# A change to a kernel

A Trainium2 kernel in raw Bass. Each change is traced through the code before it is run; then its result is given, and at the end why.

## The inputs

The reference program's inputs, by name, type and shape:

~~~text
x: float32 [32, 512, 256]
adj: int32 [32, 512, 512]
L0_gnn_W: float32 [256, 256]
L0_gnn_a: float32 [512, 1]
L1_gnn_W: float32 [256, 256]
L1_gnn_a: float32 [1, 512]
L2_gnn_w_rel1: float32 [2, 256, 256]
L2_gnn_w_root1: float32 [256, 256]
L2_gnn_b1: float32 [256]
L2_gnn_w_rel2: float32 [2, 256, 256]
L2_gnn_w_root2: float32 [256, 256]
L2_gnn_b2: float32 [256]
L3_gnn_W: float32 [256, 256]
L3_gnn_a: float32 [512, 1]
~~~

## The kernel

This version passes the check below. Parts that the changes do not touch are left out, as marked.

~~~python
from contextlib import ExitStack
import concourse.bass as bass
from concourse import mybir
F32 = mybir.dt.float32
F32R = mybir.dt.float32r
BF16 = mybir.dt.bfloat16
I32 = mybir.dt.int32
ALU = mybir.AluOpType
ACT = mybir.ActivationFunctionType
P = 128
SLOTS = 2
MASKED = -(2.0 ** 53)
SLOPE = 0.2
EPS = 1e-5
# ... lines 15 to 21 stand in the diff
        assert next(program, "over") == "over"
def build(nc, x, adj, gat_w, gat_a, conv_rel, conv_root, conv_bias, out):
    B, N, D = x.shape
    T = N // P
    K = D // P
    ROUNDS = B // SLOTS
    WS = D + 2
    DMA = 16
    ctx = ExitStack()
    with ctx:
        def sb(name, shape, dt=F32):
            return ctx.enter_context(nc.sbuf_tensor(name, shape, dt))
        def slots(name, shape, dt=F32):
            return [sb(f"{name}_{s}", shape, dt) for s in range(SLOTS)]
# ... lines 36 to 40 left out
        kind = slots("kind", [P, T, N], BF16)
        pen = slots("pen", [P, T, N], BF16)
        pen_turned = slots("pen_turned", [P, T, N], BF16)
        edge = slots("edge", [P, T, N], F32R)
        xs = slots("xs", [P, T, D])
        h = slots("h", [P, T, D])
        h_hi = slots("h_hi", [P, T, D], F32R)
        h_lo = slots("h_lo", [P, T, D], F32R)
        ht_hi = slots("ht_hi", [P, K, N], F32R)
        ht_lo = slots("ht_lo", [P, K, N], F32R)
        score = slots("score", [P, T, N])
        prob = slots("prob", [P, T, N])
        turned_prob = slots("turned_prob", [P, T, N])
        sum_hi = slots("sum_hi", [P, K, N], F32R)
        sum_lo = slots("sum_lo", [P, K, N], F32R)
        result = [score[s][:, :, D:2 * D] for s in range(SLOTS)]
        stats = slots("stats", [P, T, 6])
# ... lines 58 to 65 stand in the diff
        row_sum = slots("row_sum", [P, T])
        inv_sum = slots("inv_sum", [P, T])
        degree = slots("degree", [P, T])
        inv_degree = slots("inv_degree", [P, T])
        wg_hi = [sb(f"wg_hi_{i}", [P, K, WS], F32R) for i in range(3)]
        wg_lo = [sb(f"wg_lo_{i}", [P, K, WS], F32R) for i in range(3)]
# ... lines 72 to 75 left out
        wa = sb("wa", [P, 3, K, 2])
        ident = sb("ident", [P, P])
        ident16 = sb("ident16", [P, P], BF16)
# ... lines 79 to 89 stand in the diff
        wa_done = sem("wa_done")
        w_hi_done = sem("w_hi_done")
        weights_ready = sem("weights_ready")
        def sems_of(**events_per_graph):
            return [sems(name) for name in events_per_graph]
# ... lines 95 to 113 stand in the diff
            for i, (lh, ll, rh, rl) in enumerate(pairs):
                pe.matmul(acc, lh, rh, start=(first and i == 0), stop=False)
                pe.matmul(acc, lh, rl, start=False, stop=False)
                mm = pe.matmul(acc, ll, rh, start=False, stop=(last_stop and i == len(pairs) - 1))
            return mm
# ... lines 119 to 127 left out
        def _(sp):
# ... lines 129 to 140 left out
            for i, w in enumerate((gat_w[0], gat_w[1], gat_w[2], conv_root[0], conv_rel[0][1],
                                   conv_root[1], conv_rel[1][1])):
                sp.dma_start(raw(i), w.rearrange("(k p) o -> p k o", p=P)).then_inc(weights_in, DMA)
            for i, a in enumerate(gat_a):
                sp.dma_start(vectors[:, i, :], a.rearrange("(q a) b -> q (a b)", q=1).to_broadcast([P, 2 * D]))\
                    .then_inc(weights_in, DMA)
            for c in range(2):
                sp.dma_start(bias_raw[:, c, :], conv_bias[c].rearrange("(q d) -> q d", q=1))\
                    .then_inc(weights_in, DMA)
# ... lines 150 to 158 left out
            for s in range(SLOTS):
# ... lines 160 to 214 stand in the diff
                        pool.wait_ge(relu_ready[s], 4 * n + t + 1)
                        pool.tensor_tensor(xs[s][:, t, :], xs[s][:, t, :], score[s][:, t, 0:D], ALU.add)\
                            .then_inc(x_ready[s], 1)
                    elif what == "out" and layer == 3:
                        pool.wait_ge(elu_ready[s], 6 * n + 2 + t + 1)
                        pool.tensor_tensor(result[s][:, t, :], xs[s][:, t, :], score[s][:, t, 0:D], ALU.add)\
# ... lines 221 to 268 stand in the diff
                for what, t in BACK_STEPS[layer]:
                    e = 12 * n + 4 * g + t + 1
# ... lines 271 to 279 stand in the diff
                                       bias=neg_max[s][:, t:t + 1], accum_out=row_sum[s][:, t:t + 1])\
# ... lines 281 to 307 stand in the diff
                    act.activation(score[s][:, half, :], ps[s][:, half, :], ACT.Copy).then_inc(root_ready[s], 1)
                    yield
# ... lines 310 to 323 stand in the diff
            dve.wait_ge(w1_turned, 1)
            dve.tensor_copy(raw(W1), ps[0][:, 0:K, 0:D]).then_inc(wa_done, 1)
# ... lines 326 to 342 left out
            for hi, _, full in splits:
                dve.tensor_copy(hi, full).then_inc(w_hi_done, 1)
            dve.wait_ge(w_hi_done, len(splits))
# ... lines 346 to 368 stand in the diff
                own = 1 if layer == 3 else 0
                if layer == 0:
# ... lines 371 to 380 stand in the diff
                    dve.wait_ge(pent_ps[s], n + 1)
                    dve.wait_ge(q_ready[s], 12 * n + 4)
# ... lines 383 to 397 stand in the diff
                own = 1 if layer == 3 else 0
                penalties = pen_turned if layer == 3 else pen
                for what, t in BACK_STEPS[layer]:
# ... lines 401 to 407 stand in the diff
                                dve.wait_ge(pen_ready[s], 2 * n + g + 1)
# ... lines 409 to 415 stand in the diff
                        dve.memset(settled[:], 0.0)
                        dve.tensor_tensor_reduce(score[s][:, t, :], prob[s][:, t, :], penalties[s][:, t, :],
                                                 -1.0, -LOWEST, ALU.add, ALU.min, neg_max[s][:, t:t + 1])\
                            .then_inc(q_ready[s], 1)
                    elif what == "copy":
                        dve.wait_ge(p_ready[s], e)
                        dve.reciprocal(inv_sum[s][:, t:t + 1], row_sum[s][:, t:t + 1]).then_inc(inv_ready[s], 1)
                        if layer == 3:
                            dve.wait_ge(wh_ready[s], 3 * n + g + 1)
                            dve.wait_ge(inv_ready[s], e)
                            dve.tensor_scalar(h[s][:, t, :], h[s][:, t, :], inv_sum[s][:, t:t + 1], None, ALU.mult)\
                                .then_inc(scaled_ready[s], 1)
# ... lines 428 to 434 stand in the diff
                        y = score[s][:, t, 0:D]
# ... lines 436 to 555 stand in the diff
                            pe.wait_ge(scaled_ready[s], 4 * n + 4)
                            pe.wait_ge(p_ready[s], 12 * n + 4 * g + 4)
                        else:
                            pe.wait_ge(pt_ready[s], 8 * n + 4 * g + t + 1)
                        for j in range(T):
                            if layer == 3:
# ... lines 562 to 588 stand in the diff
                        acc = ps[s][:, half, i * D:(i + 1) * D]
                        split3(pe, acc, [(ht_hi[s][:, k, cols], ht_lo[s][:, k, cols],
# ... lines 591 to 593 left out
                        mm = pe.matmul(acc, ones_row[:], bias_lo[:, c, :], start=False, stop=True)
                    mm.then_inc(root_ps[s], 1)
# ... lines 596 to 604 stand in the diff
                                           start=(i == 0 and t == 0), stop=(i == 1 and t == T - 1))
                    mm.then_inc(agg_ps[s], 1)
# ... lines 607 to 615 stand in the diff
                        mm = split3(pe, ps[s][:, 2 + half, i * D:(i + 1) * D],
                                    [(sum_hi[s][:, k, cols], sum_lo[s][:, k, cols],
                                      wc_hi[2 * c + 1][:, k, :], wc_lo[2 * c + 1][:, k, :]) for k in range(K)])
# ... lines 619 to 626 stand in the diff
def kernel(**inputs):
# ... lines 628 to 643 left out
~~~

## The check

Each version is built for the chip and then run in the instruction-level simulator with its race detector on. The run must end, and the outputs must be finite and agree with the reference within bounds. A version can fail by a data race, a semaphore race, a deadlock, NaN or inf, wrong values, a read of memory that it has not written, or a refusal by the build. The simulator fills memory that was never written with NaN and refuses most reads of bytes that still belong to an earlier tile.

## Change 1, to the kernel above

~~~diff
--- before.py
+++ after.py
@@ -15,7 +15,7 @@
 LOWEST = -3.0e38
 GAT_OF_LAYER = {0: 0, 1: 1, 3: 2}
 def interleave(*programs):
-    turns = sorted(((i + 0.5) / steps, which) for which, (_, steps) in enumerate(programs) for i in range(steps))
+    turns = sorted((at, which) for which, (_, times) in enumerate(programs) for at in times)
     for _, which in turns:
         next(programs[which][0])
     for program, _ in programs:
@@ -58,8 +58,6 @@
         mean_var = slots("mean_var", [P, T, 2])
         var_eps = slots("var_eps", [P, T])
         rstd = slots("rstd", [P, T])
-        mean_rstd = slots("mean_rstd", [P, T])
-        neg_mean_rstd = slots("neg_mean_rstd", [P, T])
         sd = slots("sd", [P, T, 2])
         own_slope = slots("own_slope", [P, T])
         neg_max = slots("neg_max", [P, T])
@@ -79,11 +77,14 @@
         ones_row = sb("ones_row", [1, P], F32R)
         ones_col = sb("ones_col", [P, 2], F32R)
         settled = sb("settled", [P, 1])
-        eps_t = sb("eps_t", [P, T])
         half_t = sb("half_t", [P, T])
-        zero_t = sb("zero_t", [P, T])
         ps = [ctx.enter_context(nc.psum_tensor(f"ps_{s}", [P, T, 512], F32)) for s in range(SLOTS)]
         assert T == 4 and K == 2 and D == 256 and N == 512
+        BANK = (3, 0, 1, 2)
+        def other(s):
+            return turned_prob[s][:, T - 1, :]
+        def turned(s, half):
+            return ps[s][:, half, :].rearrange("p (k n) -> p k n", k=K)
         weights_in = sem("weights_in")
         consts = sem("consts")
         w1_turned = sem("w1_turned")
@@ -95,19 +96,21 @@
         x_in, adj_in, out_stored, kind_ready, pen_ready, edge_ready = sems_of(
             x_in=DMA, adj_in=DMA, out_stored=DMA, kind_ready=1, pen_ready=2, edge_ready=1)
         pent_ps, pent_ready, deg_ps, deg_ready, stats_ready, mv_ready = sems_of(
-            pent_ps=1, pent_ready=1, deg_ps=1, deg_ready=2, stats_ready=4, mv_ready=4)
-        ln_step, h_ready, ht_ps, hth_ready, htl_ready, wh_ps = sems_of(
-            ln_step=16, h_ready=16, ht_ps=5, hth_ready=5, htl_ready=5, wh_ps=3)
-        sd_ready, wh_ready, own_slope_ready, bc_ps, slope_ready, leaky_ready = sems_of(
-            sd_ready=3, wh_ready=3, own_slope_ready=3, bc_ps=3, slope_ready=12, leaky_ready=12)
-        q_ready, p_ready, inv_ready, scaled_ready, pt_ps, pt_ready = sems_of(
-            q_ready=12, p_ready=12, inv_ready=12, scaled_ready=4, pt_ps=8, pt_ready=8)
-        att_ps, relu_ready, elu_exp, elu_clamped, elu_ready, x_ready = sems_of(
-            att_ps=12, relu_ready=4, elu_exp=4, elu_clamped=8, elu_ready=6, x_ready=16)
-        hh_ready, hl_ready, agg_ps, agh_ready, agl_ready, root_ps = sems_of(
-            hh_ready=2, hl_ready=2, agg_ps=4, agh_ready=4, agl_ready=4, root_ps=4)
-        root_ready, rel_ps, u_ready, ce_ready, h1_ready = sems_of(
-            root_ready=4, rel_ps=4, u_ready=4, ce_ready=4, h1_ready=2)
+            pent_ps=1, pent_ready=1, deg_ps=1, deg_ready=2, stats_ready=8, mv_ready=8)
+        eps_ready, rstd_ready, xn_ready, ht_ps, hth_ready, htl_ready = sems_of(
+            eps_ready=8, rstd_ready=8, xn_ready=16, ht_ps=10, hth_ready=10, htl_ready=10)
+        sd_ps, sd_ready, own_slope_ready, other_ps, other_ready, wh_ps = sems_of(
+            sd_ps=3, sd_ready=3, own_slope_ready=3, other_ps=3, other_ready=3, wh_ps=3)
+        wh_ready, slope_ready, leaky_ready, q_ready, p_ready, inv_ready = sems_of(
+            wh_ready=3, slope_ready=12, leaky_ready=12, q_ready=12, p_ready=12, inv_ready=12)
+        scaled_ready, pt_ps, pt_ready, att_ps, relu_ready, elu_exp = sems_of(
+            scaled_ready=4, pt_ps=8, pt_ready=8, att_ps=12, relu_ready=4, elu_exp=4)
+        elu_clamped, elu_ready, x_ready, hh_ready, hl_ready, agg_ps = sems_of(
+            elu_clamped=8, elu_ready=6, x_ready=16, hh_ready=4, hl_ready=4, agg_ps=4)
+        agh_ready, agl_ready, root_ps, root_ready, rel_ps, u_ready = sems_of(
+            agh_ready=4, agl_ready=4, root_ps=4, root_ready=4, rel_ps=4, u_ready=4)
+        ce_ready, h1_ready = sems_of(
+            ce_ready=4, h1_ready=4)
         def first(n):
             return isinstance(n, int) and n == 0
         def split3(pe, acc, pairs, last_stop=True, first=True):
@@ -160,55 +163,67 @@
                 store(s, ROUNDS - 1)
             for s in range(SLOTS):
                 sp.wait_ge(out_stored[s], DMA * ROUNDS)
-        ROWS = "s0 s1 e0 s2 e1 c0 s3 e2 c1 p0 e3 c2 p1 o0 c3 p2 o1 p3 o2 o3"
-        COLUMNS = "s0 s1 e0 s2 e1 c0 s3 e2 c1 e3 c2 c3 p0 p1 o0 p2 o1 p3 o2 o3"
-        WORDS = dict(s="score", e="exp", c="copy", p="product", o="out")
-        BACK_STEPS = {layer: [(WORDS[w[0]], int(w[1])) for w in (COLUMNS if layer == 3 else ROWS).split()]
+        WORDS = dict(s="score", e="exp", c="copy", p="product", o="out", w="weights", v="values")
+        PLAN = {
+            "front": [0.0, 1.5, 3.0, 4.0, 5.0, 6.5],
+            "rows": dict(s0=0.0, s1=1.5, w0=1.6, e0=2.0, s2=3.0, e1=3.5, v0=4.0, c0=4.2, s3=4.5, e2=5.0, c1=5.5,
+                         p0=5.7, e3=6.5, c2=7.0, p1=7.2, o0=8.0, c3=8.2, p2=8.7, o1=9.5, p3=10.2, o2=11.0, o3=12.5),
+            "columns": dict(s0=0.0, s1=1.5, w0=1.6, e0=2.0, s2=3.0, e1=3.5, v0=4.0, c0=4.2, s3=4.5, e2=5.0, c1=5.5,
+                            e3=6.5, c2=6.7, c3=7.0, p0=7.5, p1=9.0, o0=9.2, p2=10.5, o1=10.7, p3=12.0, o2=12.2,
+                            o3=14.0),
+            "norm": [0.0, 1.5],
+            "conv": [0.0, 1.0, 2.0, 3.5, 5.0, 6.7, 8.5, 10.0, 11.3, 12.6],
+        }
+        LASTS = dict(front=8.0, rows=13.5, columns=15.0, norm=3.0, conv=14.0)
+        BACK_STEPS = {layer: [(WORDS[w[0]], int(w[1])) for w in PLAN["columns" if layer == 3 else "rows"]]
                       for layer in (0, 1, 3)}
-        FRONT, BACK, CONV = 5, 20, 11
-        BEHIND = 3
-        def run(eng, front, back, conv):
-            def segment(i, s, n):
-                return [(front(s, 0, n), FRONT), (back(s, 0, n), BACK), (front(s, 1, n), FRONT),
-                        (back(s, 1, n), BACK), (conv(s, 0, n), CONV), (conv(s, 1, n), CONV),
-                        (front(s, 3, n), FRONT), (back(s, 3, n), BACK)][i]
-            for i in range(8):
-                interleave(segment(i, 0, 0), *([segment(i + BEHIND - 8, 1, 0)] if i + BEHIND >= 8 else []))
+        KINDS = ["front", "rows", "front", "rows", "norm", "conv", "conv", "front", "columns"]
+        STARTS = [sum(LASTS[kind] for kind in KINDS[:i]) for i in range(len(KINDS) + 1)]
+        HALFWAY = 4
+        def times(i, offset):
+            plan = PLAN[KINDS[i]]
+            return [STARTS[i] + offset + at for at in (plan.values() if isinstance(plan, dict) else plan)]
+        def run(eng, front, back, norm, conv):
+            def segments(which, s, n, offset):
+                every = [lambda: front(s, 0, n), lambda: back(s, 0, n), lambda: front(s, 1, n),
+                         lambda: back(s, 1, n), lambda: norm(s, n), lambda: conv(s, 0, n), lambda: conv(s, 1, n),
+                         lambda: front(s, 3, n), lambda: back(s, 3, n)]
+                return [(every[i](), times(i, offset)) for i in which]
+            late, early = range(HALFWAY, len(KINDS)), range(HALFWAY)
+            whole = range(len(KINDS))
+            second = STARTS[-1] - STARTS[HALFWAY]
+            interleave(*segments(whole, 0, 0, 0), *segments(early, 1, 0, second))
             with eng.Fori(1, ROUNDS) as n:
-                for i in range(8):
-                    j = i + BEHIND
-                    interleave(segment(i, 0, n), segment(j - 8, 1, n) if j >= 8 else segment(j, 1, n - 1))
-            for j in range(BEHIND, 8):
-                interleave(segment(j, 1, ROUNDS - 1))
+                interleave(*segments(late, 1, n - 1, -STARTS[HALFWAY]), *segments(whole, 0, n, 0),
+                           *segments(early, 1, n, second))
+            interleave(*segments(late, 1, ROUNDS - 1, 0))
         @block.gpsimd
         def _(pool):
             pool.memset(ident[:], 0.0).then_inc(consts, 1)
             pool.memset(ident16[:], 0.0).then_inc(consts, 1)
             pool.memset(ones_row[:].bitcast(F32), 1.0).then_inc(consts, 1)
             pool.memset(ones_col[:].bitcast(F32), 1.0).then_inc(consts, 1)
-            pool.memset(eps_t[:], EPS).then_inc(consts, 1)
             pool.memset(half_t[:], -0.5).then_inc(consts, 1)
-            pool.memset(zero_t[:], 0.0).then_inc(consts, 1)
-            pool.wait_ge(consts, 7)
+            pool.wait_ge(consts, 5)
             for m in (ident, ident16):
                 pool.affine_select(out=m[:], in_=m[:], compare_op=ALU.not_equal, fill=1.0, base=0,
                                    pattern=[[-1, P]], channel_multiplier=1).then_inc(consts, 1)
-            def layernorm_columns(s, layer, n):
-                k = 4 * layer
-                pool.wait_ge(mv_ready[s], 4 * n + layer + 1)
-                pool.tensor_tensor(var_eps[s][:], mean_var[s][:, :, 1], eps_t[:], ALU.add).then_inc(ln_step[s], 1)
-                pool.wait_ge(ln_step[s], 16 * n + k + 1)
-                pool.tensor_tensor(rstd[s][:], var_eps[s][:], half_t[:], ALU.pow).then_inc(ln_step[s], 1)
-                pool.wait_ge(ln_step[s], 16 * n + k + 2)
-                pool.tensor_tensor(mean_rstd[s][:], mean_var[s][:, :, 0], rstd[s][:], ALU.mult)\
-                    .then_inc(ln_step[s], 1)
-                pool.wait_ge(ln_step[s], 16 * n + k + 3)
-                pool.tensor_tensor(neg_mean_rstd[s][:], zero_t[:], mean_rstd[s][:], ALU.subtract)\
-                    .then_inc(ln_step[s], 1)
+            def rstd_of(s, layer, half, n):
+                two = slice(2 * half, 2 * half + 2)
+                pool.wait_ge(eps_ready[s], 8 * n + 2 * layer + half + 1)
+                pool.tensor_tensor(rstd[s][:, two], var_eps[s][:, two], half_t[:, two], ALU.pow)\
+                    .then_inc(rstd_ready[s], 1)
             def front(s, layer, n):
-                layernorm_columns(s, layer, n)
-                for _ in range(FRONT):
-                    yield
+                rstd_of(s, layer, 0, n)
+                yield
+                rstd_of(s, layer, 1, n)
+                for _ in PLAN["front"][1:]:
+                    yield
+            def norm(s, n):
+                rstd_of(s, 2, 0, n)
+                yield
+                rstd_of(s, 2, 1, n)
+                yield
             def back(s, layer, n):
                 for what, t in BACK_STEPS[layer]:
                     if what == "out" and layer == 0:
@@ -221,48 +236,48 @@
                             .then_inc(x_ready[s], 1)
                     yield
             def conv(s, c, n):
-                if c == 0:
-                    layernorm_columns(s, 2, n)
-                pool.wait_ge(hh_ready[s], 2 * n + c + 1)
-                pool.tensor_tensor(h_lo[s][:], h[s][:], h_hi[s][:].bitcast(F32), ALU.subtract)\
-                    .then_inc(hl_ready[s], 1)
-                for _ in range(CONV - 1):
-                    yield
-                if c == 1:
-                    for half in range(2):
+                yield
+                for half in range(2):
+                    if c == 1:
+                        two = slice(2 * half, 2 * half + 2)
+                        pool.wait_ge(hh_ready[s], 4 * n + 2 * c + half + 1)
+                        pool.tensor_tensor(h_lo[s][:, two, :], h[s][:, two, :], h_hi[s][:, two, :].bitcast(F32),
+                                           ALU.subtract).then_inc(hl_ready[s], 1)
+                    yield
+                for _ in range(5):
+                    yield
+                for half in range(2):
+                    if c == 1:
                         pool.wait_ge(elu_ready[s], 6 * n + half + 1)
                         for i in range(2):
                             t = 2 * half + i
                             pool.tensor_tensor(xs[s][:, t, :], xs[s][:, t, :], prob[s][:, half, i * D:(i + 1) * D],
                                                ALU.add).then_inc(x_ready[s], 1)
-                yield
-            run(pool, front, back, conv)
+                    yield
+            run(pool, front, back, norm, conv)
         @block.scalar
         def _(act):
-            act.wait_ge(consts, 9)
-            def normalise(s, layer, n):
-                act.wait_ge(ln_step[s], 16 * n + 4 * layer + 4)
-                for t in range(T):
-                    act.activation(h[s][:, t, :], xs[s][:, t, :], ACT.Relu, scale=rstd[s][:, t:t + 1],
-                                   bias=neg_mean_rstd[s][:, t:t + 1]).then_inc(h_ready[s], 1)
-            def turned_hi(s, turn, n):
-                act.wait_ge(ht_ps[s], 5 * n + turn + 1)
-                act.activation(ht_hi[s][:], ps[s][:, 0:K, :], ACT.Copy).then_inc(hth_ready[s], 1)
+            act.wait_ge(consts, 7)
+            def turned_hi(s, turn, half, n, what):
+                nodes = slice(half * 2 * P, (half + 1) * 2 * P)
+                act.wait_ge(ht_ps[s], 10 * n + 2 * turn + half + 1)
+                act.activation(ht_hi[s][:, :, nodes], turned(s, half), what).then_inc(hth_ready[s], 1)
             def front(s, layer, n):
                 g = GAT_OF_LAYER[layer]
                 turn = {0: 0, 1: 1, 3: 4}[layer]
-                normalise(s, layer, n)
-                yield
-                turned_hi(s, turn, n)
+                yield
+                yield
+                turned_hi(s, turn, 0, n, ACT.Relu)
+                yield
+                turned_hi(s, turn, 1, n, ACT.Relu)
+                yield
                 if layer == 0:
                     act.wait_ge(pent_ps[s], n + 1)
                     act.activation(pen_turned[s][:], ps[s][:, 2:4, :].bitcast(BF16).rearrange(
                         "p b (t i) -> p (b t) i", t=2), ACT.Copy).then_inc(pent_ready[s], 1)
                 yield
-                yield
-                act.wait_ge(sd_ready[s], 3 * n + g + 1)
-                act.activation(h[s][:], ps[s][:, :, 0:D], ACT.Copy).then_inc(wh_ready[s], 1)
-                yield
+                act.wait_ge(other_ps[s], 3 * n + g + 1)
+                act.activation(other(s), ps[s][:, 2, :], ACT.Copy).then_inc(other_ready[s], 1)
                 yield
             def back(s, layer, n):
                 g = GAT_OF_LAYER[layer]
@@ -271,9 +286,12 @@
                     if what == "score":
                         if t == 0:
                             act.wait_ge(own_slope_ready[s], 3 * n + g + 1)
-                            act.wait_ge(bc_ps[s], 3 * n + g + 1)
                         act.activation(prob[s][:, t, :], ps[s][:, 2, :], ACT.Identity, scale=SLOPE,
                                        bias=own_slope[s][:, t:t + 1]).then_inc(slope_ready[s], 1)
+                    elif what == "values":
+                        act.wait_ge(wh_ps[s], 3 * n + g + 1)
+                        act.activation(h[s][:].rearrange("p (b t) d -> p b (t d)", b=2), ps[s][:, 0:2, :], ACT.Copy)\
+                            .then_inc(wh_ready[s], 1)
                     elif what == "exp":
                         act.wait_ge(q_ready[s], e)
                         act.activation(prob[s][:, t, :], score[s][:, t, :], ACT.Exp, scale=-1.0,
@@ -281,27 +299,26 @@
                             .then_inc(p_ready[s], 1)
                     elif what == "copy" and layer != 3:
                         act.wait_ge(pt_ps[s], 8 * n + 4 * g + t + 1)
-                        act.activation(turned_prob[s][:, t, :], ps[s][:, t, :], ACT.Copy).then_inc(pt_ready[s], 1)
+                        act.activation(turned_prob[s][:, t, :], ps[s][:, BANK[t], :], ACT.Copy).then_inc(pt_ready[s], 1)
                     elif what == "out" and layer == 0:
                         act.wait_ge(inv_ready[s], e)
                         act.wait_ge(att_ps[s], e)
-                        act.activation(score[s][:, t, 0:D], ps[s][:, t, 0:D], ACT.Relu,
+                        act.activation(score[s][:, t, 0:D], ps[s][:, BANK[t], 0:D], ACT.Relu,
                                        scale=inv_sum[s][:, t:t + 1]).then_inc(relu_ready[s], 1)
                     elif what == "out" and layer == 3:
                         act.wait_ge(att_ps[s], e)
-                        act.activation(score[s][:, t, 0:D], ps[s][:, t, 0:D], ACT.Exp).then_inc(elu_exp[s], 1)
-                    yield
+                        act.activation(score[s][:, t, 0:D], ps[s][:, BANK[t], 0:D], ACT.Exp).then_inc(elu_exp[s], 1)
+                    yield
+            def norm(s, n):
+                yield
+                yield
             def conv(s, c, n):
-                if c == 0:
-                    normalise(s, 2, n)
-                    act.wait_ge(h_ready[s], 16 * n + 12)
-                else:
-                    act.wait_ge(h1_ready[s], 2 * n + 2)
-                act.activation(h_hi[s][:], h[s][:], ACT.Copy).then_inc(hh_ready[s], 1)
-                yield
-                turned_hi(s, 2 + c, n)
-                yield
-                yield
+                what = ACT.Copy if c else ACT.Relu
+                for half in range(2):
+                    two = slice(2 * half, 2 * half + 2)
+                    turned_hi(s, 2 + c, half, n, what)
+                    act.activation(h_hi[s][:, two, :], h[s][:, two, :], what).then_inc(hh_ready[s], 1)
+                    yield
                 yield
                 for half in range(2):
                     act.wait_ge(root_ps[s], 4 * n + 2 * c + half + 1)
@@ -310,14 +327,13 @@
                 for k in range(K):
                     act.wait_ge(agg_ps[s], 4 * n + 2 * c + k + 1)
                     act.activation(sum_hi[s][:, k, :], ps[s][:, 2 + k, :], ACT.Copy).then_inc(agh_ready[s], 1)
-                yield
-                yield
+                    yield
                 for half in range(2):
                     act.wait_ge(u_ready[s], 4 * n + 2 * c + half + 1)
                     act.activation(prob[s][:, half, :], score[s][:, 2 + half, :], ACT.Exp).then_inc(ce_ready[s], 1)
                     yield
                 yield
-            run(act, front, back, conv)
+            run(act, front, back, norm, conv)
         @block.vector
         def _(dve):
             dve.wait_ge(weights_in, 12 * DMA)
@@ -346,23 +362,37 @@
             for hi, lo, full in splits:
                 dve.tensor_tensor(lo, full, hi.bitcast(F32), ALU.subtract).then_inc(weights_ready, 1)
             assert len(splits) == N_SPLITS
-            def layernorm(s, layer, n):
-                if layer == 0:
-                    dve.wait_ge(x_in[s], DMA * (n + 1))
-                else:
-                    dve.wait_ge(x_ready[s], 16 * n + 4 * layer)
-                for t in range(T):
+            def statistics(s, layer, half, n):
+                for t in (2 * half, 2 * half + 1):
+                    if layer == 0:
+                        dve.wait_ge(x_in[s], DMA * (n + 1))
+                    else:
+                        dve.wait_ge(x_ready[s], 16 * n + 4 * (layer - 1) + t + 1)
                     st = dve.bn_stats(stats[s][:, t, :], xs[s][:, t, :])
                 st.then_inc(stats_ready[s], 1)
-                dve.wait_ge(stats_ready[s], 4 * n + layer + 1)
+                dve.wait_ge(stats_ready[s], 8 * n + 2 * layer + half + 1)
                 dve.memset(settled[:], 0.0)
-                for t in range(T):
+                for t in (2 * half, 2 * half + 1):
                     agg = dve.bn_aggr(mean_var[s][:, t, :], stats[s][:, t, :])
                 agg.then_inc(mv_ready[s], 1)
-            def turned_lo(s, turn, n):
-                dve.wait_ge(hth_ready[s], 5 * n + turn + 1)
-                dve.tensor_tensor(ht_lo[s][:], ps[s][:, 0:K, :], ht_hi[s][:].bitcast(F32), ALU.subtract)\
-                    .then_inc(htl_ready[s], 1)
+                two = slice(2 * half, 2 * half + 2)
+                dve.wait_ge(mv_ready[s], 8 * n + 2 * layer + half + 1)
+                dve.tensor_scalar(var_eps[s][:, two], mean_var[s][:, two, 1], EPS, None, ALU.add)\
+                    .then_inc(eps_ready[s], 1)
+            def normalised(s, layer, half, n):
+                dve.wait_ge(rstd_ready[s], 8 * n + 2 * layer + half + 1)
+                for t in (2 * half, 2 * half + 1):
+                    dve.tensor_scalar(h[s][:, t, :], xs[s][:, t, :], mean_var[s][:, t, 0:1], rstd[s][:, t:t + 1],
+                                      ALU.subtract, ALU.mult).then_inc(xn_ready[s], 1)
+            def turned_lo(s, turn, half, n, relu=True):
+                nodes = slice(half * 2 * P, (half + 1) * 2 * P)
+                dve.wait_ge(hth_ready[s], 10 * n + 2 * turn + half + 1)
+                lo, hi = ht_lo[s][:, :, nodes], ht_hi[s][:, :, nodes].bitcast(F32)
+                if relu:
+                    dve.scalar_tensor_tensor(out=lo, in0=turned(s, half), scalar=0.0, in1=hi, op0=ALU.max,
+                                             op1=ALU.subtract).then_inc(htl_ready[s], 1)
+                else:
+                    dve.tensor_tensor(lo, turned(s, half), hi, ALU.subtract).then_inc(htl_ready[s], 1)
             def front(s, layer, n):
                 g = GAT_OF_LAYER[layer]
                 turn = {0: 0, 1: 1, 3: 4}[layer]
@@ -371,10 +401,20 @@
                     dve.wait_ge(adj_in[s], DMA * (n + 1))
                     dve.tensor_scalar(kind[s][:], adj_raw[s][:], 2.0, -1.0, ALU.min, ALU.max)\
                         .then_inc(kind_ready[s], 1)
+                statistics(s, layer, 0, n)
+                yield
+                statistics(s, layer, 1, n)
+                if layer == 0:
                     dve.wait_ge(kind_ready[s], n + 1)
                     dve.tensor_scalar(pen[s][:], kind[s][:], 0.0, MASKED, ALU.is_le, ALU.mult)\
                         .then_inc(pen_ready[s], 1)
-                layernorm(s, layer, n)
+                normalised(s, layer, 0, n)
+                yield
+                normalised(s, layer, 1, n)
+                yield
+                turned_lo(s, turn, 0, n)
+                yield
+                turned_lo(s, turn, 1, n)
                 if layer == 0:
                     dve.tensor_scalar(edge[s][:], kind[s][:], 1.0, None, ALU.is_equal).then_inc(edge_ready[s], 1)
                 if layer == 1:
@@ -383,15 +423,17 @@
                     dve.tensor_scalar(pen[s][:], kind[s][:], 0.0, MASKED, ALU.is_equal, ALU.mult)\
                         .then_inc(pen_ready[s], 1)
                 yield
-                turned_lo(s, turn, n)
-                yield
-                yield
-                dve.wait_ge(wh_ps[s], 3 * n + g + 1)
-                dve.tensor_copy(sd[s][:], ps[s][:, :, D:WS]).then_inc(sd_ready[s], 1)
+                dve.wait_ge(sd_ps[s], 3 * n + g + 1)
+                dve.tensor_copy(sd[s][:].rearrange("p t c -> p (t c)"), ps[s][:, 0, 0:2 * T]).then_inc(sd_ready[s], 1)
                 dve.wait_ge(sd_ready[s], 3 * n + g + 1)
                 dve.tensor_scalar(own_slope[s][:], sd[s][:, :, own], SLOPE, None, ALU.mult)\
                     .then_inc(own_slope_ready[s], 1)
-                yield
+                if layer == 1:
+                    dve.wait_ge(deg_ps[s], n + 1)
+                    dve.tensor_scalar(degree[s][:], ps[s][:, 3, 0:2 * T].rearrange("p (t two) -> p t two", two=2)[:, :, 0],
+                                      1.0, None, ALU.max).then_inc(deg_ready[s], 1)
+                    dve.wait_ge(deg_ready[s], 2 * n + 1)
+                    dve.reciprocal(inv_degree[s][:], degree[s][:]).then_inc(deg_ready[s], 1)
                 yield
             def back(s, layer, n):
                 g = GAT_OF_LAYER[layer]
@@ -401,7 +443,7 @@
                     e = 12 * n + 4 * g + t + 1
                     if what == "score":
                         if t == 0:
-                            dve.wait_ge(bc_ps[s], 3 * n + g + 1)
+                            dve.wait_ge(other_ready[s], 3 * n + g + 1)
                             if layer == 3:
                                 dve.wait_ge(pent_ready[s], n + 1)
                             else:
@@ -409,7 +451,7 @@
                             if layer == 0 and not first(n):
                                 dve.wait_ge(out_stored[s], DMA * n)
                         dve.wait_ge(slope_ready[s], e)
-                        dve.scalar_tensor_tensor(out=prob[s][:, t, :], in0=ps[s][:, 3, :],
+                        dve.scalar_tensor_tensor(out=prob[s][:, t, :], in0=other(s),
                                                  scalar=sd[s][:, t, own:own + 1], in1=prob[s][:, t, :],
                                                  op0=ALU.add, op1=ALU.max).then_inc(leaky_ready[s], 1)
                         dve.wait_ge(leaky_ready[s], e)
@@ -428,7 +470,7 @@
                     elif what == "out" and layer == 1:
                         dve.wait_ge(inv_ready[s], e)
                         dve.wait_ge(att_ps[s], e)
-                        dve.scalar_tensor_tensor(out=xs[s][:, t, :], in0=ps[s][:, t, 0:D],
+                        dve.scalar_tensor_tensor(out=xs[s][:, t, :], in0=ps[s][:, BANK[t], 0:D],
                                                  scalar=inv_sum[s][:, t:t + 1], in1=xs[s][:, t, :],
                                                  op0=ALU.mult, op1=ALU.add).then_inc(x_ready[s], 1)
                     elif what == "out" and layer == 3:
@@ -436,120 +478,144 @@
                         dve.wait_ge(elu_exp[s], 4 * n + t + 1)
                         dve.tensor_scalar(y, y, 1.0, -1.0, ALU.min, ALU.add).then_inc(elu_clamped[s], 1)
                         dve.wait_ge(elu_clamped[s], 8 * n + 4 + t + 1)
-                        dve.tensor_tensor(y, ps[s][:, t, 0:D], y, ALU.max).then_inc(elu_ready[s], 1)
-                    yield
+                        dve.tensor_tensor(y, ps[s][:, BANK[t], 0:D], y, ALU.max).then_inc(elu_ready[s], 1)
+                    yield
+            def norm(s, n):
+                statistics(s, 2, 0, n)
+                yield
+                statistics(s, 2, 1, n)
+                normalised(s, 2, 0, n)
+                normalised(s, 2, 1, n)
+                yield
             def conv(s, c, n):
-                if c == 0:
-                    layernorm(s, 2, n)
-                yield
-                if c == 0:
-                    dve.wait_ge(deg_ps[s], n + 1)
-                    dve.tensor_scalar(degree[s][:], ps[s][:, 3, 0:2 * T].rearrange("p (t two) -> p t two", two=2)[:, :, 0],
-                                      1.0, None, ALU.max).then_inc(deg_ready[s], 1)
-                turned_lo(s, 2 + c, n)
-                if c == 0:
-                    dve.wait_ge(deg_ready[s], 2 * n + 1)
-                    dve.reciprocal(inv_degree[s][:], degree[s][:]).then_inc(deg_ready[s], 1)
-                yield
-                yield
-                yield
+                yield
+                for half in range(2):
+                    turned_lo(s, 2 + c, half, n, relu=(c == 0))
+                    if c == 0:
+                        two = slice(2 * half, 2 * half + 2)
+                        dve.wait_ge(hh_ready[s], 4 * n + half + 1)
+                        dve.scalar_tensor_tensor(out=h_lo[s][:, two, :], in0=h[s][:, two, :], scalar=0.0,
+                                                 in1=h_hi[s][:, two, :].bitcast(F32), op0=ALU.max, op1=ALU.subtract)\
+                            .then_inc(hl_ready[s], 1)
+                    yield
                 yield
                 yield
                 for k in range(K):
                     dve.wait_ge(agh_ready[s], 4 * n + 2 * c + k + 1)
                     dve.tensor_tensor(sum_lo[s][:, k, :], ps[s][:, 2 + k, :], sum_hi[s][:, k, :].bitcast(F32),
                                       ALU.subtract).then_inc(agl_ready[s], 1)
-                yield
-                for half in range(2):
-                    dve.wait_ge(deg_ready[s], 2 * n + 2)
-                    dve.wait_ge(root_ready[s], 4 * n + 2 * c + half + 1)
-                    dve.wait_ge(rel_ps[s], 4 * n + 2 * c + half + 1)
-                    for i in range(2):
-                        t = 2 * half + i
-                        u = dve.scalar_tensor_tensor(
-                            out=score[s][:, 2 + half, i * D:(i + 1) * D], in0=ps[s][:, 2 + half, i * D:(i + 1) * D],
-                            scalar=inv_degree[s][:, t:t + 1], in1=score[s][:, half, i * D:(i + 1) * D],
-                            op0=ALU.mult, op1=ALU.add)
-                    u.then_inc(u_ready[s], 1)
-                    if half == 0:
-                        yield
-                yield
-                for half in range(2):
-                    y = prob[s][:, half, :]
-                    dve.wait_ge(ce_ready[s], 4 * n + 2 * c + half + 1)
-                    dve.tensor_scalar(y, y, 1.0, -1.0, ALU.min, ALU.add).then_inc(elu_clamped[s], 1)
-                    dve.wait_ge(elu_clamped[s], 8 * n + 2 * c + half + 1)
-                    if c == 0:
-                        dve.tensor_tensor(h[s][:, 2 * half:2 * half + 2, :].rearrange("p a b -> p (a b)"),
-                                          score[s][:, 2 + half, :], y, ALU.max).then_inc(h1_ready[s], 1)
-                    else:
-                        dve.tensor_tensor(y, score[s][:, 2 + half, :], y, ALU.max).then_inc(elu_ready[s], 1)
-                    yield
-            run(dve, front, back, conv)
+                    yield
+                for half in range(3):
+                    if half < 2:
+                        dve.wait_ge(root_ready[s], 4 * n + 2 * c + half + 1)
+                        dve.wait_ge(rel_ps[s], 4 * n + 2 * c + half + 1)
+                        for i in range(2):
+                            t = 2 * half + i
+                            u = dve.scalar_tensor_tensor(
+                                out=score[s][:, 2 + half, i * D:(i + 1) * D],
+                                in0=ps[s][:, 2 + half, i * D:(i + 1) * D], scalar=inv_degree[s][:, t:t + 1],
+                                in1=score[s][:, half, i * D:(i + 1) * D], op0=ALU.mult, op1=ALU.add)
+                        u.then_inc(u_ready[s], 1)
+                    if half > 0:
+                        b = half - 1
+                        y = prob[s][:, b, :]
+                        dve.wait_ge(ce_ready[s], 4 * n + 2 * c + b + 1)
+                        dve.tensor_scalar(y, y, 1.0, -1.0, ALU.min, ALU.add).then_inc(elu_clamped[s], 1)
+                        dve.wait_ge(elu_clamped[s], 8 * n + 2 * c + b + 1)
+                        if c == 0:
+                            for i in range(2):
+                                dve.tensor_tensor(h[s][:, 2 * b + i, :], score[s][:, 2 + b, i * D:(i + 1) * D],
+                                                  y[:, i * D:(i + 1) * D], ALU.max).then_inc(h1_ready[s], 1)
+                        else:
+                            dve.tensor_tensor(y, score[s][:, 2 + b, :], y, ALU.max).then_inc(elu_ready[s], 1)
+                    yield
+            run(dve, front, back, norm, conv)
         @block.tensor
         def _(pe):
-            pe.wait_ge(consts, 9)
+            pe.wait_ge(consts, 7)
             pe.wait_ge(weights_in, 12 * DMA)
             for k in range(K):
                 for o in range(K):
                     mm = pe.transpose(ps[0][:, k, o * P:(o + 1) * P], raw(W1_RAW)[:, o, k * P:(k + 1) * P], ident[:])
             mm.then_inc(w1_turned, 1)
             pe.wait_ge(weights_ready, N_SPLITS)
-            def turn_h(s, turn, n, ready, event):
-                for t in range(T):
-                    if ready == "h_ready":
-                        pe.wait_ge(h_ready[s], 16 * n + event + t)
-                    elif t == 0:
-                        pe.wait_ge(h1_ready[s], 2 * n + 2)
+            def turn_h(s, turn, half, n):
+                for t in (2 * half, 2 * half + 1):
+                    if turn == 3:
+                        pe.wait_ge(h1_ready[s], 4 * n + t + 1)
+                    else:
+                        pe.wait_ge(xn_ready[s], 16 * n + 4 * {0: 0, 1: 1, 2: 2, 4: 3}[turn] + t + 1)
                     for k in range(K):
-                        mm = pe.transpose(ps[s][:, k, t * P:(t + 1) * P], h[s][:, t, k * P:(k + 1) * P], ident[:])
+                        mm = pe.transpose(turned(s, half)[:, k, (t % 2) * P:(t % 2 + 1) * P], h[s][:, t, k * P:(k + 1) * P],
+                                          ident[:])
                 mm.then_inc(ht_ps[s], 1)
             def front(s, layer, n):
                 g = GAT_OF_LAYER[layer]
                 turn = {0: 0, 1: 1, 3: 4}[layer]
-                other = 0 if layer == 3 else 1
+                if layer == 0 and not first(n):
+                    pe.wait_ge(x_ready[s], 16 * n)
+                if layer == 1:
+                    pe.wait_ge(edge_ready[s], n + 1)
+                    pe.wait_ge(x_ready[s], 16 * n + 1)
+                    for j in range(T):
+                        for i in range(T):
+                            mm = pe.matmul(ps[s][:, 3, 2 * j:2 * j + 2], edge[s][:, i, j * P:(j + 1) * P],
+                                           ones_col[:], start=(i == 0), stop=(i == T - 1))
+                    mm.then_inc(deg_ps[s], 1)
+                yield
                 if layer == 0:
                     pe.wait_ge(pen_ready[s], 2 * n + 1)
-                    if not first(n):
-                        pe.wait_ge(x_ready[s], 16 * n)
-                    turned = ps[s][:, 2:4, :].bitcast(BF16).rearrange("p b (t i) -> p (b t) i", t=2)
+                    turned_pen = ps[s][:, 2:4, :].bitcast(BF16).rearrange("p b (t i) -> p (b t) i", t=2)
                     for j in range(T):
                         for i in range(T):
-                            mm = pe.transpose(turned[:, j, i * P:(i + 1) * P], pen[s][:, i, j * P:(j + 1) * P], ident16[:])
+                            mm = pe.transpose(turned_pen[:, j, i * P:(i + 1) * P], pen[s][:, i, j * P:(j + 1) * P], ident16[:])
                     mm.then_inc(pent_ps[s], 1)
-                turn_h(s, turn, n, "h_ready", 4 * layer + 1)
-                yield
-                yield
-                pe.wait_ge(hth_ready[s], 5 * n + turn + 1)
-                pe.wait_ge(htl_ready[s], 5 * n + turn + 1)
+                yield
+                turn_h(s, turn, 0, n)
+                yield
+                turn_h(s, turn, 1, n)
+                yield
+                for half in range(2):
+                    pe.wait_ge(hth_ready[s], 10 * n + 2 * turn + 2)
+                    pe.wait_ge(htl_ready[s], 10 * n + 2 * turn + 2)
+                    for t in (2 * half, 2 * half + 1):
+                        c = slice(t * P, (t + 1) * P)
+                        mm = split3(pe, ps[s][:, 0, 2 * t:2 * t + 2],
+                                    [(ht_hi[s][:, k, c], ht_lo[s][:, k, c], wg_hi[g][:, k, D:WS], wg_lo[g][:, k, D:WS])
+                                     for k in range(K)])
+                mm.then_inc(sd_ps[s], 1)
                 if layer == 0:
                     pe.wait_ge(pent_ready[s], n + 1)
-                for t in range(T):
-                    c = slice(t * P, (t + 1) * P)
-                    mm = split3(pe, ps[s][:, t, 0:WS],
-                                [(ht_hi[s][:, k, c], ht_lo[s][:, k, c], wg_hi[g][:, k, :], wg_lo[g][:, k, :])
-                                 for k in range(K)])
-                mm.then_inc(wh_ps[s], 1)
-                yield
-                yield
-                pe.wait_ge(sd_ready[s], 3 * n + g + 1)
-                pe.wait_ge(wh_ready[s], 3 * n + g + 1)
-                for bank in (2, 3):
-                    for t in range(T):
-                        mm = pe.transpose(ps[s][:, bank, t * P:(t + 1) * P],
-                                          sd[s][:, t, other:other + 1].to_broadcast([P, P]), ident[:])
-                mm.then_inc(bc_ps[s], 1)
+                c = D if layer == 3 else D + 1
+                mm = split3(pe, ps[s][:, 2, :],
+                            [(wg_hi[g][:, k, c:c + 1].to_broadcast([P, P]), wg_lo[g][:, k, c:c + 1].to_broadcast([P, P]),
+                              ht_hi[s][:, k, :], ht_lo[s][:, k, :]) for k in range(K)])
+                mm.then_inc(other_ps[s], 1)
+                yield
                 yield
             def back(s, layer, n):
                 g = GAT_OF_LAYER[layer]
                 for what, t in BACK_STEPS[layer]:
                     e = 12 * n + 4 * g + t + 1
-                    if what == "exp" and layer != 3:
-                        if t >= 2:
-                            pe.wait_ge(q_ready[s], 12 * n + 4 * g + 4)
+                    if what == "weights":
+                        pe.wait_ge(sd_ready[s], 3 * n + g + 1)
+                        for i in range(T):
+                            c = slice(i * P, (i + 1) * P)
+                            mm = split3(pe, ps[s][:, i // 2, (i % 2) * D:(i % 2 + 1) * D],
+                                        [(ht_hi[s][:, k, c], ht_lo[s][:, k, c], wg_hi[g][:, k, 0:D], wg_lo[g][:, k, 0:D])
+                                         for k in range(K)])
+                        mm.then_inc(wh_ps[s], 1)
+                    elif what == "exp" and layer != 3:
+                        if t == 0 and layer == 1:
+                            pe.wait_ge(deg_ready[s], 2 * n + 1)
+                        if t == 1:
+                            pe.wait_ge(wh_ready[s], 3 * n + g + 1)
+                        if t == 3:
+                            pe.wait_ge(slope_ready[s], 12 * n + 4 * g + 4)
                         pe.wait_ge(p_ready[s], e)
                         for j in range(T):
-                            mm = pe.transpose(ps[s][:, t, j * P:(j + 1) * P], prob[s][:, t, j * P:(j + 1) * P], ident[:])
+                            mm = pe.transpose(ps[s][:, BANK[t], j * P:(j + 1) * P], prob[s][:, t, j * P:(j + 1) * P],
+                                              ident[:])
                         mm.then_inc(pt_ps[s], 1)
                     elif what == "product":
                         if layer == 3:
@@ -562,27 +628,21 @@
                                 weights = prob[s][:, j, t * P:(t + 1) * P]
                             else:
                                 weights = turned_prob[s][:, t, j * P:(j + 1) * P]
-                            mm = pe.matmul(ps[s][:, t, 0:D], weights, h[s][:, j, :], start=(j == 0), stop=(j == T - 1))
+                            mm = pe.matmul(ps[s][:, BANK[t], 0:D], weights, h[s][:, j, :], start=(j == 0),
+                                           stop=(j == T - 1))
                         mm.then_inc(att_ps[s], 1)
                     yield
+            def norm(s, n):
+                yield
+                yield
             def conv(s, c, n):
-                if c == 0:
-                    turn_h(s, 2, n, "h_ready", 9)
-                    pe.wait_ge(edge_ready[s], n + 1)
-                    pe.wait_ge(x_ready[s], 16 * n + 8)
-                    for j in range(T):
-                        for i in range(T):
-                            mm = pe.matmul(ps[s][:, 3, 2 * j:2 * j + 2], edge[s][:, i, j * P:(j + 1) * P],
-                                           ones_col[:], start=(i == 0), stop=(i == T - 1))
-                    mm.then_inc(deg_ps[s], 1)
-                else:
-                    turn_h(s, 3, n, "h1_ready", 2)
-                yield
-                yield
-                for half in range(2):
-                    if half == 0:
-                        pe.wait_ge(hth_ready[s], 5 * n + 3 + c)
-                        pe.wait_ge(htl_ready[s], 5 * n + 3 + c)
+                turn_h(s, 2 + c, 0, n)
+                yield
+                turn_h(s, 2 + c, 1, n)
+                yield
+                for half in range(2):
+                    pe.wait_ge(hth_ready[s], 10 * n + 2 * (2 + c) + 2)
+                    pe.wait_ge(htl_ready[s], 10 * n + 2 * (2 + c) + 2)
                     for i in range(2):
                         t = 2 * half + i
                         cols = slice(t * P, (t + 1) * P)
@@ -596,9 +656,8 @@
                     yield
                 for k in range(K):
                     if k == 0:
-                        pe.wait_ge(hh_ready[s], 2 * n + c + 1)
-                        pe.wait_ge(hl_ready[s], 2 * n + c + 1)
-                        pe.wait_ge(deg_ready[s], 2 * n + 1)
+                        pe.wait_ge(hh_ready[s], 4 * n + 2 * c + 2)
+                        pe.wait_ge(hl_ready[s], 4 * n + 2 * c + 2)
                     for i, part in enumerate((h_hi, h_lo)):
                         for t in range(T):
                             mm = pe.matmul(ps[s][:, 2 + k, :], part[s][:, t, k * P:(k + 1) * P], edge[s][:, t, :],
@@ -607,9 +666,8 @@
                     yield
                 yield
                 for half in range(2):
-                    if half == 0:
-                        pe.wait_ge(agh_ready[s], 4 * n + 2 * c + 2)
-                        pe.wait_ge(agl_ready[s], 4 * n + 2 * c + 2)
+                    pe.wait_ge(agh_ready[s], 4 * n + 2 * c + 2)
+                    pe.wait_ge(agl_ready[s], 4 * n + 2 * c + 2)
                     for i in range(2):
                         t = 2 * half + i
                         cols = slice(t * P, (t + 1) * P)
@@ -619,8 +677,7 @@
                     mm.then_inc(rel_ps[s], 1)
                     yield
                 yield
-                yield
-            run(pe, front, back, conv)
+            run(pe, front, back, norm, conv)
 N_SPLITS = 11
 _INS = ["x", "adj", "L0_gnn_W", "L0_gnn_a", "L1_gnn_W", "L1_gnn_a", "L2_gnn_w_rel1", "L2_gnn_w_root1",
         "L2_gnn_b1", "L2_gnn_w_rel2", "L2_gnn_w_root2", "L2_gnn_b2", "L3_gnn_W", "L3_gnn_a"]
~~~

### Trace

1. Hunks in order.
- `interleave` takes lists of times.
- `mean_rstd`, `neg_mean_rstd`, `eps_t`, `zero_t` go. `BANK = (3, 0, 1, 2)`, `other(s)` (row 3 of `turned_prob`) and `turned(s, half)` (PSUM bank 0 or 1) come in.
- Semaphores are renamed and recounted; about three more per slot.
- `run` gets timed plans, a `norm` segment and `HALFWAY = 4`.
- Pool: five memsets, `rstd_of`, halved `h_lo`.
- ACT: Relu moves to the transposed copy; `other` and `values` copies appear.
- DVE: statistics, normalise and residue by halves; `inv_degree` moves to layer 1's front.
- PE: halved transposes, `sd` into bank 0, broadcast matmul into bank 2, degrees into bank 3, a `weights` step.

2. Do the yields match the plans?
- Front has 6 times. Pool gives 1+5; ACT 6; DVE 6 (stats 0, stats 1 + normalise 0, normalise 1, lo 0, lo 1, sd); PE 6.
- Conv has 10. Pool 1+2+5+2; ACT 2+1+2+2+2+1; DVE 1+2+2+2+3; PE 2+2+2+1+2+1.
- Norm gives 2 on each engine. Back yields once per key, and the unhandled words `weights` and `values` still reach `yield`.

The assert holds and no code falls after a last yield.

3. Constants: 5 memsets plus 2 `affine_select` give 7, the value ACT and PE wait for. Pool waits for 5 first. Lines 129-140 and 326-342 are left out, so a further user of `consts` there cannot be seen.

4. Can the order of steps deadlock? STARTS = 0, 8, 21.5, 29.5, 43, 46, 60, 74, 82, 97. Slot 0 runs 0..97; slot 1's late part runs at offset -43 (norm 0, conv 3 and 17, front 31, columns 39, last step 53), its early part at 54, 62, 75.5, 83.5. One inverted pair exists: PE `e1` (base+3.5) does `pe.wait_ge(wh_ready[s], 3 * n + g + 1)`, while ACT increments it at `v0` (base+4.0). ACT work of the other slot between these times must not need PE work placed after `e1`.
- Base 8, window 11.5-12: slot 1's conv has step 6 at 11.5, a tie that the lower list index puts first. ACT there needs `agg_ps` from PE at 9.7.
- Base 29.5, window 33-33.5: slot 1's front has steps at 32.5 and 34, none inside.
- Base 62, window 65.5-66: slot 0's conv has 65 and 66.7, none inside.
- Base 83.5, window 87-87.5: slot 0's columns have `e2` at 87 and `c1` at 87.5. ACT's `e2` needs only DVE's `s2`; `c1` is empty on ACT in layer 3.

Columns have no PE `exp` work. The inversion does no harm in the prologue, a middle trip or the last trip.

5. Other waits against times.
- Front: PE at 5.0 needs DVE lo 1 at 5.0, which needs ACT hi 1 at 4.0, which needs PE at 4.0. `pent_ready` at 5.0 needs PE at 1.5. `rstd` half 0 on Pool at 0 follows DVE at 0.
- Conv: rel at 10 needs `agl` at 8.5; u0 at 10 needs rel0; exp at 10; DVE at 11.3 needs `ce`.
- `v0` needs `wh_ps` from 1.6, which needs `sd_ready` from the front.

No cycle appears.

6. Counts. `eps_ready`, `rstd_ready`, `stats_ready`, `mv_ready`: 4 layers × 2 = 8. `xn_ready`: 4×4 = 16. `ht_ps`, `hth`, `htl`: 5 turns × 2 = 10; for turn 4, `10 * n + 10` is the full round. `hh_ready`: 4; `h1_ready`: 4, one per tile. `hl_ready` has two writers, DVE for c=0 and Pool for c=1, but Pool's comes after `hh_ready` of c=1, which follows `h1_ready`, hence the c=0 aggregation that waited for both DVE increments. `x_ready` similarly passes between Pool and DVE only across finished layers. For n=0 and n=1 the values run on without a gap.

7. PSUM banks in front and rows.
- Degrees write bank 3 in layer 1 after `x_ready 16n+1`. That is tile 0's output, and `BANK[0]` is 3: read finished.
- `turn_h` half 0 writes bank 0, tile 1's bank. DVE calls `statistics(s, layer, 1, n)` before `normalised(s, layer, 0, n)`, so `xn_ready` follows all four outputs, covering banks 1 and 2 too.
- `sd` overwrites bank 0 after both halves of `hth` and `htl`. Broadcast in bank 2 follows `pent_ready` in layer 0.
- `weights` overwrites banks 0 and 1 after `sd_ready`.
- `e0` uses bank 3: layer 1 waits `deg_ready 2n+1`. `e1`, `e2` use banks 0, 1 after `wh_ready`. `e3` uses bank 2 after all four `slope_ready`.
- Products wait for `pt_ready` of the same tile, and so for the copy of that bank.

The Trainium skill's PSUM page makes a `first_mm` clear bits over the whole bank; groups sharing a bank (`sd`, degrees, weights) each finish before the next starts, and cleared bits leave data, so nothing is lost.

8. Conv and columns banks. Root writes 0, 1 after both residue halves; c=1 transposes wait for `h1_ready`, which follows `root_ready` and the read of rel. Aggregation and rel use 2, 3 with `agl` and `agh` at 2 each. In columns, `scaled_ready 4n+4` follows DVE's wait on `wh_ready` and on `p_ready`, so banks 0 and 2 are free for products.

9. Is `h` overwritten under a reader? Products read every row of `h`. `normalised` half 0 comes after the wait for all four `x_ready`, so every product is done. In layer 0 DVE waits only `x_in`, but its own earlier layer-3 outputs waited for `elu_exp`, which follows `att_ps`. ACT's `values` follows `ht_ps`. Ordered.

10. `other(s)` shares `turned_prob` row 3. ACT writes it after `other_ps`, which PE raises after the earlier product 3. DVE reads it through `s3`; ACT's `c3` copy needs `pt_ps`, after `p_ready`, after `q_ready` of tile 3. Written before read, freed before reuse.

11. The wait on `deg_ready 2n+2` before conv's use of `inv_degree` is removed. Is the same-engine read stale? The VectorE page warns that back-to-back dependent instructions need a semaphore, and that one intervening DVE op suffices. Here DVE has since waited on its own later results (`leaky_ready`), and its queue is FIFO. The reciprocal precedes by a whole layer.

12. Values and operands. `(xn max 0) - hi` matches Relu in ACT's high part; c=0 reads un-rectified `h` and rectifies both halves; c=1 uses Copy and plain subtract. `sd` column order 2t+c matches `[P, T, 2]`. The broadcast gives w·hT on every partition, column D in layer 3, else D+1, as the old `other` chose. Each residue instruction has one PSUM input. `to_broadcast` on an F32R stationary operand is new; its column step 0 lies in the tensor engine page's allowed range, and nothing printed forbids it, though the builder's view is unseen.

13. Weighing: no fault was followed to a failure. The riskiest new access is PE's write of bank 0 at `e1`, against ACT's read there; `pe.wait_ge(wh_ready[s], 3 * n + g + 1)` closes it, and step 4 clears its inverted timing. Remaining doubt lies in the F32R broadcast operand and the left-out lines. The forecast is a pass.

Verdict before the run: it passes the check (chance of passing: 80 in 100).

### Result

The version passed the check.

## Why change 1 passed

A near version failed with a data race:

~~~text
PsumBankConflict: PSUM bank conflict (core 0): Activation READ(ps_0) and the earlier PE WRITE(ps_0) both use PSUM bank 0, partitions 0-31, and nothing orders them: the earlier instruction is PE instruction #27 and engine Activation is only synchronized with PE instructions through #24.
Prior Instruction I-2706 :  PE Matmult wait:S[xn_ready_0]>=4 out=[dt.float32@ps_0_set+384:[[2048, 128], [1, 128]]] in=[dt.float32@ident_set:[[128, 128], [1, 128]], dt.float32@h_0_set+768:[[1024, 128], [1, 128]]] start_tensor_calc=True stop_tensor_calc=True is_transpose=True tile_size=(128, 128) tile_position=(0, 0) 
[cut]
~~~

From that version to this one (the hunks that bear on the fault; one other is left out):

~~~diff
--- before.py
+++ after.py
@@ -84,4 +84,6 @@
         def other(s):
             return turned_prob[s][:, T - 1, :]
+        def turned(s, half):
+            return ps[s][:, half, :].rearrange("p (k n) -> p k n", k=K)
         weights_in = sem("weights_in")
         consts = sem("consts")
@@ -260,5 +262,5 @@
                 nodes = slice(half * 2 * P, (half + 1) * 2 * P)
                 act.wait_ge(ht_ps[s], 10 * n + 2 * turn + half + 1)
-                act.activation(ht_hi[s][:, :, nodes], ps[s][:, 0:K, nodes], what).then_inc(hth_ready[s], 1)
+                act.activation(ht_hi[s][:, :, nodes], turned(s, half), what).then_inc(hth_ready[s], 1)
             def front(s, layer, n):
                 g = GAT_OF_LAYER[layer]
@@ -386,12 +388,10 @@
                 nodes = slice(half * 2 * P, (half + 1) * 2 * P)
                 dve.wait_ge(hth_ready[s], 10 * n + 2 * turn + half + 1)
-                for k in range(K):
-                    lo, full, hi = ht_lo[s][:, k, nodes], ps[s][:, k, nodes], ht_hi[s][:, k, nodes].bitcast(F32)
-                    if relu:
-                        tl = dve.scalar_tensor_tensor(out=lo, in0=full, scalar=0.0, in1=hi, op0=ALU.max,
-                                                      op1=ALU.subtract)
-                    else:
-                        tl = dve.tensor_tensor(lo, full, hi, ALU.subtract)
-                tl.then_inc(htl_ready[s], 1)
+                lo, hi = ht_lo[s][:, :, nodes], ht_hi[s][:, :, nodes].bitcast(F32)
+                if relu:
+                    dve.scalar_tensor_tensor(out=lo, in0=turned(s, half), scalar=0.0, in1=hi, op0=ALU.max,
+                                             op1=ALU.subtract).then_inc(htl_ready[s], 1)
+                else:
+                    dve.tensor_tensor(lo, turned(s, half), hi, ALU.subtract).then_inc(htl_ready[s], 1)
             def front(s, layer, n):
                 g = GAT_OF_LAYER[layer]
@@ -547,5 +547,6 @@
                         pe.wait_ge(xn_ready[s], 16 * n + 4 * {0: 0, 1: 1, 2: 2, 4: 3}[turn] + t + 1)
                     for k in range(K):
-                        mm = pe.transpose(ps[s][:, k, t * P:(t + 1) * P], h[s][:, t, k * P:(k + 1) * P], ident[:])
+                        mm = pe.transpose(turned(s, half)[:, k, (t % 2) * P:(t % 2 + 1) * P], h[s][:, t, k * P:(k + 1) * P],
+                                          ident[:])
                 mm.then_inc(ht_ps[s], 1)
             def front(s, layer, n):
~~~

The easiest place to break is the halved transpose. ACT's wait for half 0, `act.wait_ge(ht_ps[s], 10 * n + 2 * turn + half + 1)`, does not hold PE back from half 1, which waits only for `xn_ready` (in turn 3, `h1_ready`). So ACT or DVE can read half 0 while PE writes half 1.

The line that keeps this right is `return ps[s][:, half, :].rearrange("p (k n) -> p k n", k=K)`: half 0 lies wholly in bank 0, half 1 in bank 1. The next writer of bank 0, the `sd` product in a front and the root product in a conv, waits for both halves of `hth_ready` and `htl_ready`.

The near version put node columns of both halves in both banks. ACT read `ps[s][:, 0:K, nodes]`, and PE wrote `ps[s][:, k, t * P:(t + 1) * P]`. The message's write at +384 is 3·128 with k = 0: tile 3, half 1, bank 0. Counting PE instructions gives 4 transposes for W1, 16 for the penalties and 4 for half 0, so 24, exactly where Activation's knowledge ends; #27 is tile 3's first.

The deciding rule is in the message and the PSUM page: two engines on one bank and quadrant must be ordered, whatever the columns.

On a chip. No chip run of this version is shown, and a pass in the simulator leaves that open.

The trace in hindsight. The forecast was right, but the deciding risk was passed over. Step 7 covers `turn_h` half 0 against earlier outputs and `sd` after both halves. No step asks whether half 1's writes meet the reads of half 0; step 1 only lists "PSUM bank 0 or 1".

Step 12 has two false statements. "column step 0 lies in the tensor engine page's allowed range": that range, -1,023 to 1,024, is a condition for Fast Weight Load, which also excludes FP32, and not a legality rule. "Each residue instruction has one PSUM input": the `h_lo` residues have none, both inputs being in SBUF.

The counts in steps 2 to 6 recompute as written. The pass settles that build and simulator accept the broadcast F32R operand. Step 3's doubt about further `consts` users rested on left-out lines.

To carry over. When a PSUM hand-off is split into halves so that one is read while the other is written, map each half to its banks: disjoint columns of one bank and quadrant still conflict unless the two engines' accesses are ordered.
